# A change to a kernel

A Trainium2 kernel in raw Bass. Each change is traced through the code before it is run; then its result is given, and at the end why.

## The inputs

From the reference program:

~~~python
kernel_name = 'mk_macaron_d1_jaxref_r8_58b2b0'
~~~

The reference program's inputs, by name, type and shape:

~~~text
L0_attn_x: float32 [32, 256, 128]
L0_attn_Wq: float32 [128, 128]
L0_attn_bq: float32 [128]
L0_attn_Wk: float32 [128, 128]
L0_attn_bk: float32 [128]
L0_attn_Wv: float32 [128, 128]
L0_attn_bv: float32 [128]
L0_attn_gamma: float32 [128]
L0_attn_beta: float32 [128]
L0_ffn_k0: bool [256, 512]
L0_ffn_k1: bool [512, 512]
L0_ffn_k2: bool [512, 128]
L0_ffn_s0: float32 []
L0_ffn_s1: float32 []
L0_ffn_s2: float32 []
~~~

## The kernel

This version passes the check below. Parts that the changes do not touch are left out, as marked.

~~~python
import numpy as np
from contextlib import ExitStack
import concourse.bass as bass
from concourse import mybir
from concourse.alu_op_type import AluOpType as ALU
F32 = mybir.dt.float32
F16 = mybir.dt.float16
U8 = mybir.dt.uint8
ACT = mybir.ActivationFunctionType
AX = mybir.AxisListType
RMAX = bass.bass_isa.ReduceOp.max
P = 128
SEQ = 256
TILE = 512
TT = TILE // P
HEADS, HD = 16, 8
GROUPS, LANES = 4, 4
ROWS = 32
PARTS = 3
SLOTS = PARTS + 1
CTX_ROWS = ROWS // 2
V_COLS = ROWS + CTX_ROWS
UNITS = 32
PAIRS = UNITS // 2
HALF = 16
HB = 8
MAXES = HB // 2
HIDDEN = 512
KC = HIDDEN // P
EPS = 1e-5
XN_SCALE = 2.0 ** 8
W0_UNIT = 0.5
W1_UNIT = 2.0 ** -8
Q_MAX = 2.0 ** 13
M_UNIT = 2.0 ** -14
FFN_OUT = 0.5 * 2 * 2 / (XN_SCALE * W0_UNIT / 2 * W1_UNIT)
PIECES = 16
PACE_ZERO = {5 + piece: piece for piece in range(PIECES)}
PACE_ALONE = {8 + piece * 23 // 15: piece for piece in range(PIECES)}
PACE_LAST = {3 + piece: piece for piece in range(PIECES)}
MISC = [("CT0", 7), ("LNT", 9), ("Q", 12), ("K", 14), ("CT1", 23), ("V", 29)]
AT = dict(MISC)
AT_ZERO = {"LNT": 2, "Q": 4, "K": 6, "V": 8}
AT_OWN_LAST = {"CT0": 7, "CT1": 19}
AT_LAST = {"CT0": 3, "CT1": 9}
AT_CONTEXT = {0: (0, 1), 3: (2,), 4: (3,), 16: (4, 5), 19: (6,), 20: (7,)}
AT_CONTEXT_EARLY = {0: (0, 1), 3: (2,), 5: (3,), 7: (4,), 8: (5,), 13: (6,), 16: (7,)}
AT_CONTEXT_OWN = (21, 25, 29)
AT_CONTEXT_LAST = (0, 3, 5, 7, 8)
AT_MAX = (10, 19, 26, 3)
AT_MAX_EARLY = (10, 17, 25, 2)
PREP_USES = ("LNT", "Q", "K", "V")
Z_USES = 10
Q_SPREADS = PARTS + 1
SPREADS = Q_SPREADS + PARTS
SPREADS_FIRST = 4
PROBS = 6
WARM_UP = 16
AT_STATS_A, AT_STATS_B, AT_STATS_PREP = (3, 6), (23, 27), (19, 26)
AT_STATS_A_ALONE, AT_STATS_B_ZERO, AT_STATS_PREP_ZERO = (3, 4), (28, 29), (25, 31)
AT_STATS_NEXT_A, AT_STATS_NEXT_A_LAST = 27, 15
AT_STATS_TAIL, AT_STATS_TAIL_EARLY, AT_STATS_TAIL_LAST = (11, 28), (11, 22), (8, 11)
FFN_IN = {2: 0, 3: 1, 4: 2, 5: 3}
FFN_MID = tuple((6 + n, 2 * n, 2 * n + 2) for n in range(8))
FFN_MID_DONE = {7: 0, 9: 1, 11: 2, 13: 3}
FFN_OUT_AT = {14: (0, 1), 15: (2, 3)}
FFN_RESIDUAL = 15
class Iteration:
    def __init__(self, t, par, cur=True, prev=True, prep=True, ffn_a=None, ffn_b=None,
                 next_a=None, next_b=None, misc_base=None, pace=None, own_contexts=False):
        self.t, self.par, self.cur, self.prev, self.prep = t, par, cur, prev, prep
        self.ffn_a, self.ffn_b = ffn_a, ffn_b
        self.pace = pace
        self.next_a, self.next_b = next_a, next_b
        self.own_contexts = own_contexts
        self.stats_a = cur and ffn_a is not None
        names = [n for n, _ in MISC if
                 (n in PREP_USES and prep) or (n in ("CT0", "CT1") and prev)]
        self.misc = {n: misc_base + i for i, n in enumerate(names)}
def macaron_layer(nc, x, wq, bq, wk, bk, wv, bv, gamma, beta, k0, k1, k2, s0, s1, s2, out):
    tokens = x.shape[0] * x.shape[1]
    TILES = tokens // TILE
    x_flat = x.rearrange("n s d -> (n s d)")
    out_flat = out.rearrange("n s d -> (n s d)")
    with ExitStack() as ctx:
        def sb(name, shape, dt=F32):
            return ctx.enter_context(nc.sbuf_tensor(name, shape, dt))
        def bank(name):
            return ctx.enter_context(nc.psum_tensor(name, [P, TILE], F32))
        def sem(name):
            return ctx.enter_context(nc.semaphore(name))
        ident = sb("ident", [P, P])
        ident16 = sb("ident16", [P, P], F16)
        lane_order = sb("lane_order", [P, P])
        k0_raw = sb("k0_raw", [P, 2, HIDDEN], U8)
        k1_raw = sb("k1_raw", [P, KC, HIDDEN], U8)
        k2_raw = sb("k2_raw", [P, KC, P], U8)
        w0 = sb("w0", [P, HIDDEN], F16)
        w0_diff = sb("w0_diff", [P, HIDDEN], F16)
        w1 = sb("w1", [P, KC, HIDDEN], F16)
        w2 = sb("w2", [P, KC, P], F16)
        s_raw = sb("s_raw", [P, 3])
        s_sign = sb("s_sign", [P, 2])
        s_tmp = sb("s_tmp", [P, 4])
        w0_scale = sb("w0_scale", [P, 1])
        w1_scale = sb("w1_scale", [P, 2])
        ffn_scale = sb("ffn_scale", [P, 1])
        w_raw = sb("w_raw", [P, 3, P])
        w_sq = sb("w_sq", [P, 3, P])
        w_fit = sb("w_fit", [P, 3, P])
        b_raw = sb("b_raw", [P, 3])
        b_abs = sb("b_abs", [P, 3])
        b_fit = sb("b_fit", [P, 3])
        w_norm = sb("w_norm", [P, 3])
        w_bound = sb("w_bound", [P, 3])
        w_most = sb("w_most", [P, 3])
        w_inv = sb("w_inv", [P, 3])
        w_factor = sb("w_factor", [P, 3])
        score_tmp = sb("score_tmp", [P, 1])
        score_scale = sb("score_scale", [P, 1])
        v_unscale = sb("v_unscale", [P, 1])
        wt_hi = sb("wt_hi", [P, 3, P], F16)
        wt_lo = sb("wt_lo", [P, 3, P], F16)
        gamma_b = sb("gamma_b", [P, P])
        beta_b = sb("beta_b", [P, P])
        bv_b = sb("bv_b", [P, P])
        minus_half = sb("minus_half", [P, TT])
        plus_half = sb("plus_half", [P, 3])
        eps = sb("eps", [P, TT])
        x0 = sb("x0", [P, TT, P])
        x1 = [sb(f"x1_{i}", [P, TT, P]) for i in range(2)]
        x2 = [sb(f"x2_{i}", [P, TT, P]) for i in range(2)]
        x3 = sb("x3", [P, TT, P])
        ffn_bn = sb("ffn_bn", [P, TT, 6])
        ffn_mv = sb("ffn_mv", [P, TT, 2])
        ffn_xc = sb("ffn_xc", [P, TT, P])
        ffn_ve = sb("ffn_ve", [P, TT])
        ffn_rs = sb("ffn_rs", [P, TT])
        ffn_xn = sb("ffn_xn", [P, TT, P])
        ffn_hi = sb("ffn_hi", [P, 9, TILE], F16)
        ffn_lo = sb("ffn_lo", [P, 9, TILE], F16)
        att_bn = sb("att_bn", [P, TT, 6])
        att_mv = sb("att_mv", [P, TT, 2])
        att_xc = sb("att_xc", [P, TT, P])
        att_ve = sb("att_ve", [P, TT])
        att_rs = sb("att_rs", [P, TT])
        att_xn = [sb(f"att_xn{i}", [P, TT, P]) for i in range(2)]
        att_hi = sb("att_hi", [P, TILE], F16)
        att_lo = sb("att_lo", [P, TILE], F16)
        qk_hi = [sb(f"{n}_hi", [P, TILE], F16) for n in "qk"]
        qk_lo = [sb(f"{n}_lo", [P, TILE], F16) for n in "qk"]
        q_rows = [sb(f"q_rows{i}", [P, GROUPS, TILE], F16) for i in range(2)]
        k_rows = [sb(f"k_rows{i}", [P, GROUPS, TILE], F16) for i in range(2)]
        v_cols = [sb(f"v_cols{i}", [P, TT, HEADS, V_COLS]) for i in range(2)]
# ... lines 155 to 157 left out
        max_parts = sb("max_parts", [P, 2 * LANES, 2, 2], F16)
        max_rows = sb("max_rows", [4 * LANES, SEQ], F16)
        no_max = sb("no_max", [P, TILE], F16)
        probs = [sb(f"probs{i}", [P, LANES, TILE]) for i in range(PROBS)]
        ctx_t = sb("ctx_t", [P, GROUPS, SEQ])
        den = sb("den", [P, 2, HEADS])
        ctx_n = sb("ctx_n", [P, 2, P])
# ... lines 165 to 173 left out
        x1_beta = [sb(f"x1_beta{i}", [P, TT, P]) for i in range(2)]
        ps_z = [bank(f"ps_z{i}") for i in range(2)]
        ps_s = ctx.enter_context(nc.psum_tensor("ps_s", [P, 2, TILE], F32))
        ps_t = ctx.enter_context(nc.psum_tensor("ps_t", [P, 2, TILE], F32))
        ps_c = bank("ps_c")
        ps_m = bank("ps_m")
        s_ffn_in = sem("ffn_params_loaded")
# ... lines 181 to 193 left out
        f_bn, f_mv, f_rs, f_xn = sem("ffn_bn_done"), sem("ffn_mv_done"), sem("ffn_rstd_steps"), sem("ffn_xn_done")
        z_full, z_hi, z_free = sem("z_full"), sem("z_hi_made"), sem("z_free")
        a_bn, a_mv, a_rs, a_xn = sem("att_bn_done"), sem("att_mv_done"), sem("att_rstd_steps"), sem("att_xn_done")
        m_full, m_hi, m_free = sem("misc_full"), sem("misc_hi_made"), sem("misc_free")
        mt_full, mt_free = sem("max_transposed"), sem("max_copied")
        s_spread = sem("rows_spread")
        s_full, s_max = sem("scores_full"), sem("max_done")
        s_mscaled = sem("max_scaled")
        s_mparts = sem("max_parts_made")
        s_mrows = sem("max_rows_placed")
# ... lines 204 to 211 left out
        T = TILES
        def first_ffn(tile):
            return tile if tile <= 3 else 2 * tile - 4
        def second_ffn(tile):
            return 2 * tile + 5 if tile <= T - 5 else T + tile
        def full(t, r):
            return Iteration(t, r, ffn_a=second_ffn(t - 2), ffn_b=first_ffn(t + 2),
                             next_b=first_ffn(t + 3) if t + 3 < T else None, misc_base=6 * t + 2)
        head = [Iteration(0, 0, prev=False, ffn_b=2, next_b=3, misc_base=4, pace=PACE_ZERO),
                Iteration(1, 1, ffn_b=3, next_b=4, misc_base=8)]
        LOOP_FROM, LOOP_TO = 2, TILES - 2
        tail = [Iteration(T - 2, 0, ffn_a=second_ffn(T - 4), misc_base=6 * (T - 2) + 2, pace=PACE_ALONE),
                Iteration(T - 1, 1, prep=False, ffn_a=second_ffn(T - 3), next_a=second_ffn(T - 2),
                          misc_base=6 * (T - 1) + 2, pace=PACE_ALONE, own_contexts=True),
                Iteration(T, 0, cur=False, prep=False, ffn_a=second_ffn(T - 2),
                          next_a=second_ffn(T - 1), misc_base=6 * (T - 1) + 4, pace=PACE_LAST)]
        LAST_FFN = second_ffn(T - 1)
        assert LAST_FFN == 2 * T - 1
        assert (LOOP_TO - LOOP_FROM) % 2 == 0 and LOOP_FROM % 2 == 0
        def run(eng, steps):
            for it in head:
                steps(it)
            for t in range(LOOP_FROM, LOOP_TO):
                steps(full(t, t % 2))
            for it in tail:
                steps(it)
        CONST_IDENT, CONST_NORM = 4, 10
        SETD_W0, SETD_FFN, SETD_SQUARES, SETD_BOUND, SETD_FIT, SETD_ALL = 7, 11, 13, 15, 19, 24
        AT_WT, AT_WT_HI, AT_WT_LO = 11, 12, 13
        FIRST = {3: "LNT", 4: "Q", 5: "K", 6: "V"}
        def at(it, name):
            if not it.cur:
                return AT_LAST[name]
            if it.own_contexts:
                return AT_OWN_LAST[name]
            return (AT if it.prev else AT_ZERO)[name]
        def at_max(it):
            return AT_MAX_EARLY if it.own_contexts else AT_MAX
        def at_max_last(it):
            return at_max(it)[3] if it.cur else 1
        def at_tails(it):
            return (AT_STATS_TAIL_LAST if not it.cur else AT_STATS_TAIL_EARLY if it.own_contexts
                    else AT_STATS_TAIL)
        def at_stats_a(it):
            return AT_STATS_A_ALONE if it.pace else AT_STATS_A
        def at_stats_b(it):
            return AT_STATS_B if it.prev else AT_STATS_B_ZERO
        def at_stats_prep(it):
            return AT_STATS_PREP if it.prev else AT_STATS_PREP_ZERO
        def ffn_work(it, s):
            if it.pace:
                f = it.ffn_b if it.ffn_a is None else it.ffn_a
                return [(f, it.ffn_b is None, it.pace[s])] if s in it.pace else []
            if 0 <= s < HALF and it.ffn_b is not None:
                return [(it.ffn_b, False, s)]
            if s >= HALF and it.ffn_a is not None:
                return [(it.ffn_a, True, s - HALF)]
            return []
        def softmax_pairs(it, s):
            if not it.cur:
                return it.t - 1, 1 - it.par, (HALF // 2 + s,) if s < HALF // 2 else ()
            if s % 2:
                return it.t, it.par, ()
            if s < HALF:
                return it.t - 1, 1 - it.par, ((s + HALF) // 2,) if it.prev else ()
            return it.t, it.par, ((s - HALF) // 2,)
        def contexts(it, s):
            if not it.cur:
                return it.t - 1, 1 - it.par, (AT_CONTEXT_LAST.index(s) + 3,) if s in AT_CONTEXT_LAST else ()
            if it.own_contexts and s in AT_CONTEXT_OWN:
                return it.t, it.par, (AT_CONTEXT_OWN.index(s),)
            when = AT_CONTEXT_EARLY if it.own_contexts else AT_CONTEXT
            return it.t - 1, 1 - it.par, when.get(s, ()) if it.prev else ()
        def pair_of(p):
            return p // (PAIRS // 2), p // 2 % GROUPS, 2 * (p % 2)
        def softmax_lane(p):
            return 2 - 2 * (p % 2)
        def at_least(eng, s, n):
            if not isinstance(n, int) or n > 0:
                eng.wait_ge(s, n)
        block = ctx.enter_context(nc.Block())
        @block.sync
        def _(sp):
            def start_of(t):
                return t * (TILE * P) if isinstance(t, int) else sp.snap(t * (TILE * P))
            def tile_rows(flat, start):
                return flat[bass.ds(start, TILE * P)].rearrange("(b p a d) -> p b a d", b=2, p=P, a=2)
            def load_x(start):
                sp.dma_start(x0[:].rearrange("p (b a) d -> p b a d", b=2), tile_rows(x_flat, start)).then_inc(s_x0, 16)
            def store_x3(start):
                sp.dma_start(tile_rows(out_flat, start), x3[:].rearrange("p (b a) d -> p b a d", b=2)).then_inc(s_out, 16)
            def spread(par, lo, hi):
                for n in range(lo, hi):
                    if n < Q_SPREADS:
                        src = (qk_hi[0], qk_hi[0], qk_lo[0], no_max)[n]
                        sp.dma_start(q_rows[par][n::SLOTS, :, :], src[:]).then_inc(s_spread, 16)
                    else:
                        part = n - Q_SPREADS
                        sp.dma_start(k_rows[par][part::SLOTS, :, :],
                                     (qk_lo if part == 1 else qk_hi)[1][:]).then_inc(s_spread, 16)
            def place_max(t, par, hb):
                sp.wait_ge(mt_free, 4 * t + hb + 1)
                b, g0 = hb // 2, 2 * (hb % 2)
                sp.dma_start(q_rows[par][PARTS::ROWS // 2, g0:g0 + 2, b * SEQ:(b + 1) * SEQ],
                             max_rows[:]).then_inc(s_mrows, 16)
            load_x(start_of(0))
# ... lines 318 to 326 left out
            for dst, src in ((gamma_b, gamma), (beta_b, beta), (bv_b, bv)):
                sp.dma_start(dst[:], src.partition_broadcast(P)).then_inc(s_norm_in, 16)
            sp.wait_ge(z_free, Z_USES)
            load_x(start_of(2))
            sp.wait_ge(m_free, 2)
# ... lines 332 to 334 left out
            def steps(it):
                t, par = it.t, it.par
                if t - 1 >= 2:
                    start = start_of(t - 3)
                    sp.wait_ge(z_free, Z_USES * (second_ffn(t - 3) + 1))
                    store_x3(start)
                if it.prev:
                    place_max(t - 1, 1 - par, 3)
                if it.cur and it.prev:
                    place_max(t, par, 0)
                if not it.prev:
                    sp.wait_ge(m_free, it.misc["K"] + 1)
                    spread(1 - par, 0, SPREADS)
                    place_max(t, par, 0)
                if it.next_b is not None:
                    start = start_of(t + 3)
                    sp.wait_ge(z_free, Z_USES * (it.ffn_b + 1))
                    load_x(start)
                if it.prep and it.prev:
                    sp.wait_ge(m_free, it.misc["K"] + 1)
                    sp.wait_ge(t_full, PAIRS * t + 1)
                    spread(1 - par, 0, SPREADS_FIRST)
                if it.cur:
                    place_max(t, par, 1)
                if it.prep and it.prev:
                    spread(1 - par, SPREADS_FIRST, SPREADS)
                if it.cur:
                    place_max(t, par, 2)
                if not it.cur:
                    start = start_of(t - 2)
                    sp.wait_ge(z_free, Z_USES * (it.ffn_a + 1))
                    store_x3(start)
            run(sp, steps)
            sp.wait_ge(z_free, Z_USES * (LAST_FFN + 1))
            store_x3(start_of(TILES - 1))
            sp.wait_ge(s_out, 16 * TILES)
        @block.gpsimd
        def _(pool):
            g = nc.gpsimd
            g.memset(ident[:], 0.0).then_inc(s_const, 1)
            g.memset(ident16[:], 0.0).then_inc(s_const, 1)
            pool.wait_ge(s_const, 2)
            for m in (ident, ident16):
                g.affine_select(out=m[:], in_=m[:], compare_op=ALU.not_equal, fill=1.0, base=0,
                                pattern=[[-1, P]], channel_multiplier=1).then_inc(s_const, 1)
# ... lines 380 to 390 left out
            def normalize(dst, src, mv, xc, ve, rs, n, steps_done, k, done):
                shape = [P, n, P]
                g.tensor_tensor(ve[:], mv[:, :, 1], eps[:, 0:n], ALU.add).then_inc(steps_done, 1)
                g.tensor_tensor(xc[:], src, mv[:, :, 0:1].broadcast_to(shape), ALU.subtract)
                pool.wait_ge(steps_done, k + 1)
                g.tensor_tensor(rs[:], ve[:], minus_half[:, 0:n], ALU.pow).then_inc(steps_done, 1)
                pool.wait_ge(steps_done, k + 2)
                g.tensor_tensor(dst, xc[:], rs[:].unsqueeze(2).broadcast_to(shape), ALU.mult).then_inc(done, 1)
            def ffn_norm(f, src):
                at_least(pool, z_full, Z_USES * f - (Z_USES - 1))
                pool.wait_ge(f_mv, f + 1)
                normalize(ffn_xn[:], src[:], ffn_mv, ffn_xc, ffn_ve, ffn_rs, TT, f_rs, 2 * f, f_xn)
            def att_norm(t, par):
                pool.wait_ge(a_mv, t + 1)
                normalize(att_xn[par][:], x1[par][:], att_mv, att_xc, att_ve, att_rs, TT, a_rs, 2 * t, a_xn)
            def split_max(t, hb):
                n = 4 * t + hb
                pool.wait_ge(s_max, MAXES * (n + 1))
                at_least(pool, mt_full, n)
                g.tensor_tensor(max_scaled[:], row_max[hb % 2][:], max_unit[:], ALU.mult)
                g.tensor_tensor(max_parts[:, :, 0, :], row_max[hb % 2][:], max_unit[:], ALU.mult).then_inc(s_mscaled, 1)
                pool.wait_ge(s_mscaled, n + 1)
                g.tensor_tensor(max_parts[:, :, 1, :], max_scaled[:], max_parts[:, :, 0, :],
                                ALU.subtract).then_inc(s_mparts, 1)
            def tail_y(t, b, par, use):
                pool.wait_ge(s_base, t + 1)
                pool.wait_ge(m_free, use + 1)
                g.tensor_tensor(att_y[:], ctx_n[:], xn_bv[par][:, 2 * b:2 * b + 2, :], ALU.add).then_inc(s_y, 1)
            def tail_norm(t, b, par):
                n = 2 * t + b
                pool.wait_ge(t_mv, n + 1)
                normalize(tail_n[:], att_y[:], tail_mv, tail_xc, tail_ve, tail_rs, 2, t_rs, 2 * n, t_n)
                pool.wait_ge(t_n, 2 * n + 1)
                g.tensor_tensor(tail_g[:], tail_n[:], gamma_b[:].unsqueeze(1).broadcast_to([P, 2, P]),
                                ALU.mult).then_inc(t_n, 1)
                pool.wait_ge(t_n, 2 * n + 2)
                g.tensor_tensor(x2[par][:, 2 * b:2 * b + 2, :], tail_g[:], x1_beta[par][:, 2 * b:2 * b + 2, :],
                                ALU.add).then_inc(s_x2, 1)
            def tail_base(t, par):
                at_least(pool, s_x2, 2 * (t - 1))
                g.tensor_tensor(x1_beta[par][:], x1[par][:], beta_b[:].unsqueeze(1).broadcast_to([P, TT, P]), ALU.add)
                g.tensor_tensor(xn_bv[par][:], att_xn[par][:], bv_b[:].unsqueeze(1).broadcast_to([P, TT, P]),
                                ALU.add).then_inc(s_base, 1)
            pool.wait_ge(s_const, CONST_NORM)
# ... lines 435 to 446 left out
            def steps(it):
                t, par = it.t, it.par
                if it.prev:
                    split_max(t - 1, 3)
                alone = it.pace and it.stats_a
                if alone:
                    ffn_norm(it.ffn_a, x2[par])
                if it.prep:
                    att_norm(t + 1, 1 - par)
                if not it.prev:
                    ffn_norm(it.ffn_b, x0)
                if it.cur:
                    tail_base(t, par)
                if it.stats_a and not alone:
                    ffn_norm(it.ffn_a, x2[par])
                if it.cur:
                    split_max(t, 0)
                if it.prev:
                    tail_y(t - 1, 0, 1 - par, it.misc["CT0"])
                    tail_norm(t - 1, 0, 1 - par)
                if it.cur:
                    split_max(t, 1)
                    if not it.own_contexts:
                        split_max(t, 2)
                if it.prev:
                    tail_y(t - 1, 1, 1 - par, it.misc["CT1"])
                if it.next_b is not None:
                    ffn_norm(it.next_b, x0)
                if it.prev:
                    tail_norm(t - 1, 1, 1 - par)
                if it.own_contexts:
                    split_max(t, 2)
                if it.next_a is not None:
                    ffn_norm(it.next_a, x2[1 - par])
            run(pool, steps)
        @block.tensor
        def _(pe):
            def bank_of(use):
                return ps_z[use % 2]
            def ffn_transpose(f):
                at_least(pe, z_free, Z_USES * f - 1)
                pe.wait_ge(f_xn, f + 1)
                for i in range(TT):
                    last = pe.transpose(bank_of(0)[:, i * P:(i + 1) * P], ffn_xn[:, i, :], ident[:])
                last.then_inc(z_full, 1)
            def ffn_in(f, m):
                pe.wait_ge(z_free, Z_USES * f + 1 + max(0, m - 1))
                o = bank_of(1 + m)
                pe.matmul(o[:], w0[:, m * P:(m + 1) * P], ffn_hi[:, 0, :], start=True, stop=False)
                pe.matmul(o[:], w0[:, m * P:(m + 1) * P], ffn_lo[:, 0, :], start=False, stop=True).then_inc(z_full, 1)
            def ffn_mid(f, n):
                m, k = n // KC, n % KC
                o = bank_of(5 + m)
                pe.wait_ge(z_free, Z_USES * f + max(2 + k, 4 + m))
                w = w1[:, k, m * P:(m + 1) * P]
                pe.matmul(o[:], w, ffn_hi[:, 1 + k, :], start=(k == 0), stop=False)
                last = pe.matmul(o[:], w, ffn_lo[:, 1 + k, :], start=False, stop=(k == KC - 1))
                if k == KC - 1:
                    last.then_inc(z_full, 1)
            def ffn_out(f, i, k):
                o = bank_of(9)[:, i * P:(i + 1) * P]
                if i == 0:
                    pe.wait_ge(z_free, Z_USES * f + max(6 + k, 8))
                pe.matmul(o, ffn_hi[:, 5 + k, i * P:(i + 1) * P], w2[:, k, :], start=(i == 0 and k == 0),
                          stop=False)
                last = pe.matmul(o, ffn_lo[:, 5 + k, i * P:(i + 1) * P], w2[:, k, :], start=False,
                                 stop=(i == TT - 1 and k == KC - 1))
                if i == TT - 1 and k == KC - 1:
                    last.then_inc(z_full, 1)
            def ffn_piece(f, s):
                if s == 0:
                    ffn_transpose(f)
                elif s in FFN_IN:
                    ffn_in(f, FFN_IN[s])
                for at, lo, hi in FFN_MID:
                    if s == at:
                        for n in range(lo, hi):
                            ffn_mid(f, n)
                for k in FFN_OUT_AT.get(s, ()):
                    for i in range(TT):
                        ffn_out(f, i, k)
            pairs_done, uses_done, last_max = [0], [0], {"c": 0, "m": 0}
            def misc_wait(use):
                at_least(pe, m_free, use)
                at_least(pe, mt_free, last_max["m"])
                uses_done[0] = use + 1
            def att_transpose(t, par, use):
                misc_wait(use)
                pe.wait_ge(a_xn, t + 1)
                for i in range(TT):
                    last = pe.transpose(ps_m[:, i * P:(i + 1) * P], att_xn[par][:, i, :], ident[:])
                last.then_inc(m_full, 1)
            def project(w, use):
                misc_wait(use)
                n = 0
                for ww in (wt_hi, wt_lo):
                    for xx in (att_hi, att_lo):
                        last = pe.matmul(ps_m[:], ww[:, w, :], xx[:], start=(n == 0), stop=(n == 3))
                        n += 1
                last.then_inc(m_full, 1)
            def project_v(use):
                misc_wait(use)
                for i in range(TT):
                    n = 0
                    for xx in (att_hi, att_lo):
                        for ww in (wt_hi, wt_lo):
                            last = pe.matmul(ps_m[:, i * P:(i + 1) * P], xx[:, i * P:(i + 1) * P], ww[:, 2, :],
                                             start=(n == 0), stop=(n == 3))
                            n += 1
                last.then_inc(m_full, 1)
            def scores_wait(t, p):
                n = PAIRS * t + p
                if p == 0:
                    pe.wait_ge(s_spread, 16 * SPREADS * (t + 1))
                at_least(pe, s_max, n)
            def scores(par, p, i, a):
                b, g, j = pair_of(p)
                r = slice(ROWS * (j + i), ROWS * (j + i + 1))
                c = b * SEQ + a * P
                return pe.matmul(ps_s[:, i, a * SEQ:(a + 1) * SEQ], q_rows[par][r, g, c:c + P],
                                 k_rows[par][r, g, b * SEQ:(b + 1) * SEQ], start=True, stop=True)
            def shifted_wait(t, p):
                if p % (HB // 2) == 0:
                    pe.wait_ge(s_mrows, 16 * (4 * t + p // (HB // 2) + 1))
                at_least(pe, s_exp, PAIRS * t + p)
            def shifted(par, p, i, a):
                b, g, _ = pair_of(p)
                j = softmax_lane(p) + i
                r = slice(ROWS * j, ROWS * (j + 1))
                c = b * SEQ + a * P
                return pe.matmul(ps_t[:, i, a * SEQ:(a + 1) * SEQ], k_rows[par][r, g, c:c + P],
                                 q_rows[par][r, g, b * SEQ:(b + 1) * SEQ], start=True, stop=True)
            def lanes(it, s):
                tile, parity, pairs = softmax_pairs(it, s)
                first = it.cur and s % 2 == 0
                if first:
                    scores_wait(it.t, s // 2)
                for p in pairs:
                    shifted_wait(tile, p)
                for a in range(2):
                    for i in range(2):
                        if first:
                            last = scores(it.par, s // 2, i, a)
                            if (a, i) == (1, 1):
                                last.then_inc(s_full, 1)
                    for i in range(2):
                        for p in pairs:
                            last = shifted(parity, p, i, a)
                            if (a, i) == (1, 1):
                                last.then_inc(t_full, 1)
            def context(t, par, grp):
                b, g = grp // GROUPS, grp % GROUPS
                n = 2 * GROUPS * t + grp
                pe.wait_ge(s_exp, 2 * n + 2)
                if g % 2 == 0:
                    at_least(pe, c_free, pairs_done[0])
                    at_least(pe, mt_free, last_max["c"])
                for a in range(2):
                    v = v_cols[par][:, 2 * b + a].rearrange("p h c -> p (h c)")
                    for j in range(LANES):
                        col = V_COLS * (2 * LANES * (g // 2) + 2 * j + g % 2) - CTX_ROWS * (g % 2)
                        last = pe.matmul(ps_c[ROWS * j:ROWS * (j + 1), 0:SEQ], v[:, col:col + ROWS],
                                         probs[n % PROBS][:, j, a * SEQ:(a + 1) * SEQ],
                                         start=(a == 0 and g % 2 == 0), stop=(a == 1 and g % 2 == 1))
                last.then_inc(c_full, 1)
                pairs_done[0] = GROUPS * t + (grp + 1) // 2
            def context_transpose(t, b, use):
                misc_wait(use)
                pe.wait_ge(c_free, GROUPS * t + 2 * (b + 1))
                for a in range(2):
                    for pair in range(2):
                        c = (2 * a + pair) * P
                        last = pe.transpose(ps_m[:, c:c + P], ctx_t[:, 2 * b + pair, a * P:(a + 1) * P], ident[:])
                last.then_inc(m_full, 1)
            def max_transpose(t, hb):
                if hb % 2:
                    at_least(pe, m_free, uses_done[0])
                    o = ps_m
                else:
                    at_least(pe, c_free, pairs_done[0])
                    o = ps_c
                at_least(pe, mt_free, 4 * t + hb)
                pe.wait_ge(s_mparts, 4 * t + hb + 1)
                for a in range(2):
                    last = pe.transpose(o[:].bitcast(F16)[0:4 * LANES, 2 * SEQ + a * P:2 * SEQ + (a + 1) * P],
                                        max_parts[:, a * LANES:(a + 1) * LANES].rearrange("p j c g -> p (j c g)"),
                                        ident16[:])
                last.then_inc(mt_full, 1)
                last_max["m" if hb % 2 else "c"] = 4 * t + hb + 1
            def project_weights():
                pe.wait_ge(s_setd, SETD_FIT)
                for i, order in enumerate((lane_order, lane_order, ident)):
                    pe.matmul(ps_c[:, i * P:(i + 1) * P], w_fit[:, i, :], order[:], start=True, stop=True)
                for i in range(2):
                    last = pe.matmul(ps_c[:, 3 * P + i:3 * P + i + 1], lane_order[:], b_raw[:, i:i + 1],
                                     start=True, stop=True)
                last.then_inc(s_wt, 1)
            pe.wait_ge(s_const, CONST_NORM)
            for i in range(WARM_UP):
                pe.matmul(ps_s[:, 0, :], ident16[:], ident16[:].unsqueeze(1).broadcast_to([P, TT, P]), start=True, stop=True)
            for s in range(16):
                if s == 1:
                    pe.wait_ge(s_setd, SETD_FFN)
                elif s == FFN_MID[0][0]:
                    pe.wait_ge(s_w1, 1)
                ffn_piece(0, s)
                if s == AT_WT:
                    project_weights()
            pe.wait_ge(s_setd, SETD_ALL)
            for s in range(16):
                ffn_piece(1, s)
                what = FIRST.get(s)
                if what == "LNT":
                    att_transpose(0, 0, 0)
                elif what == "Q":
                    project(0, 1)
                elif what == "K":
                    project(1, 2)
                elif what == "V":
                    project_v(3)
            def steps(it):
                t, par = it.t, it.par
                for s in range(UNITS):
                    lanes(it, s)
                    pieces = [(f, piece) for f, _, piece in ffn_work(it, s)]
                    for f, piece in pieces:
                        if piece == 0:
                            ffn_piece(f, piece)
                    tile, parity, groups = contexts(it, s)
                    for g in groups:
                        context(tile, parity, g)
                    if it.prev and s == at_max_last(it):
                        max_transpose(t - 1, 3)
                    if it.cur and s in at_max(it)[:3]:
                        max_transpose(t, at_max(it).index(s))
                    for f, piece in pieces:
                        if piece:
                            ffn_piece(f, piece)
                    if it.prev:
                        for b in range(2):
                            if s == at(it, f"CT{b}"):
                                context_transpose(t - 1, b, it.misc[f"CT{b}"])
                    if it.prep:
                        if s == at(it, "LNT"):
                            att_transpose(t + 1, 1 - par, it.misc["LNT"])
                        if s == at(it, "Q"):
                            project(0, it.misc["Q"])
                        if s == at(it, "K"):
                            project(1, it.misc["K"])
                        if s == at(it, "V"):
                            project_v(it.misc["V"])
            run(pe, steps)
            for s in range(16):
                ffn_piece(LAST_FFN, s)
        @block.scalar
        def _(act):
            a_ = nc.scalar
            def z_split(f, use):
                act.wait_ge(z_full, Z_USES * f + use + 1)
                a_.activation(ffn_hi[:, use, :], ps_z[use % 2][:], ACT.Relu if use else ACT.Copy,
                              scale=1.0 if use else XN_SCALE).then_inc(z_hi, 1)
            def ffn_piece(f, s):
                if s == 0:
                    z_split(f, 0)
                elif s in FFN_IN:
                    z_split(f, 1 + FFN_IN[s])
                elif s in FFN_MID_DONE:
                    z_split(f, 5 + FFN_MID_DONE[s])
            def att_split(use):
                act.wait_ge(m_full, use + 1)
                a_.activation(att_hi[:], ps_m[:], ACT.Copy, scale=XN_SCALE).then_inc(m_hi, 1)
            def qk_split(w, use):
                act.wait_ge(m_full, use + 1)
                a_.activation(qk_hi[w][:], ps_m[:], ACT.Identity, bias=b_fit[:, w:w + 1]).then_inc(m_hi, 1)
            def v_copy(t, par, use):
                act.wait_ge(m_full, use + 1)
                at_least(act, c_full, 2 * GROUPS * (t - 1))
                a_.activation(v_cols[par][:].rearrange("p t h c -> p (t h) c")[:, :, 0:HD],
                              ps_m[:].rearrange("p (n i) -> p n i", i=HD), ACT.Copy,
                              scale=v_unscale[:, 0:1]).then_inc(m_free, 1)
            def exps(t, p):
                grp = p // 2
                act.wait_ge(t_full, PAIRS * t + p + 1)
                n = 2 * GROUPS * t + grp
                if p % 2 == 0:
                    at_least(act, c_full, n - PROBS + 1)
                j = softmax_lane(p)
                a_.activation(probs[n % PROBS][:, j:j + 2, :], ps_t[:], ACT.Exp,
                              scale=score_scale[:, 0:1]).then_inc(s_exp, 1)
            def copy_max(t, hb):
                act.wait_ge(mt_full, 4 * t + hb + 1)
                at_least(act, s_mrows, 16 * (4 * t + hb))
                o = ps_m if hb % 2 else ps_c
                a_.activation(max_rows[:], o[:].bitcast(F16)[0:4 * LANES, 2 * SEQ:3 * SEQ], ACT.Copy).then_inc(mt_free, 1)
            def context_copy(t, grp):
                if grp % 2:
                    act.wait_ge(c_full, 2 * GROUPS * t + grp + 1)
                    a_.activation(ctx_t[:, grp // 2, :], ps_c[:, 0:SEQ], ACT.Copy).then_inc(c_free, 1)
            ffn_piece(0, 0)
            act.wait_ge(s_setd, SETD_W0)
            a_.activation(w1[:], k1_raw[:], ACT.Identity, bias=w1_scale[:, 1:2], scale=w1_scale[:, 0:1]).then_inc(s_w1, 1)
            for s in range(1, 16):
                ffn_piece(0, s)
                if s == AT_WT_HI:
                    act.wait_ge(s_wt, 1)
                    a_.activation(wt_hi[:].rearrange("p i n -> p (i n)"), ps_c[:, 0:3 * P], ACT.Copy).then_inc(s_wthi, 1)
            act.wait_ge(s_setd, SETD_ALL)
            for s in range(16):
                ffn_piece(1, s)
                what = FIRST.get(s)
                if what == "LNT":
                    att_split(0)
                elif what == "Q":
                    qk_split(0, 1)
                elif what == "K":
                    qk_split(1, 2)
                elif what == "V":
                    act.wait_ge(s_vfill[0], 2)
                    v_copy(0, 0, 3)
                elif s == 7:
                    act.wait_ge(m_free, 3)
                    act.wait_ge(s_kfill[0], 1)
                    for part in range(PARTS):
                        a_.dma_start(k_rows[0][part::SLOTS, :, :],
                                     (qk_lo if part == 1 else qk_hi)[1][:]).then_inc(s_spread, 16)
            act.wait_ge(s_vfill[1], 2)
            def steps(it):
                t, par = it.t, it.par
                for s in range(UNITS):
                    if it.prev and s - 1 == at_max_last(it):
                        copy_max(t - 1, 3)
                    if it.cur and s - 1 in at_max(it)[:3]:
                        copy_max(t, at_max(it).index(s - 1))
                    tile, _, pairs = softmax_pairs(it, s)
                    for p in pairs:
                        exps(tile, p)
                    pieces = [(f, piece) for f, _, piece in ffn_work(it, s)]
                    for f, piece in pieces:
                        if piece == 0:
                            ffn_piece(f, piece)
                    tile, _, groups = contexts(it, s)
                    for g in groups:
                        context_copy(tile, g)
                    for f, piece in pieces:
                        if piece:
                            ffn_piece(f, piece)
                    if it.prep:
                        if s == at(it, "LNT"):
                            att_split(it.misc["LNT"])
                        if s == at(it, "Q"):
                            qk_split(0, it.misc["Q"])
                        if s == at(it, "K"):
                            qk_split(1, it.misc["K"])
                        if s == at(it, "V"):
                            v_copy(t + 1, 1 - par, it.misc["V"])
# ... lines 802 to 805 left out
        def _(dve):
            v = nc.vector
            done = [0]
            def step(ins):
                done[0] += 1
                ins.then_inc(s_setd, 1)
            def so_far():
                dve.wait_ge(s_setd, done[0])
# ... lines 814 to 832 left out
            def setup_squares():
                dve.wait_ge(s_proj_in, 16 * 6)
                step(v.tensor_tensor(w_sq[:], w_raw[:], w_raw[:], ALU.mult))
                so_far()
                step(v.tensor_reduce(w_bound[:], w_sq[:], AX.X, ALU.add))
                assert done[0] == SETD_SQUARES
            def setup_bound():
                step(v.scalar_tensor_tensor(out=b_abs[:], in0=b_raw[:], scalar=-1.0, in1=b_raw[:], op0=ALU.mult, op1=ALU.max))
                so_far()
                dve.wait_ge(s_setp, 1)
                step(v.scalar_tensor_tensor(out=w_inv[:], in0=w_norm[:], scalar=float(P) ** 0.5, in1=b_abs[:],
                                            op0=ALU.mult, op1=ALU.add))
                assert done[0] == SETD_BOUND
# ... lines 846 to 858 left out
            def setup_projections():
                step(v.tensor_scalar(score_tmp[:], w_norm[:, 0:1], w_norm[:, 1:2], Q_MAX ** -2, ALU.mult, ALU.mult))
                so_far()
                step(v.tensor_scalar(score_scale[:], score_tmp[:], float(1.0 / np.sqrt(HD)), None, ALU.mult))
                step(v.tensor_scalar(v_unscale[:], w_norm[:, 2:3], 1.0 / Q_MAX, None, ALU.mult))
                dve.wait_ge(s_wthi, 1)
                step(v.tensor_tensor(b_fit[:, 0:2], ps_c[:, 3 * P:3 * P + 2], w_factor[:, 0:2], ALU.mult))
                step(v.tensor_tensor(wt_lo[:].rearrange("p i n -> p (i n)"), ps_c[:, 0:3 * P],
                                     wt_hi[:].rearrange("p i n -> p (i n)"), ALU.subtract))
                assert done[0] == SETD_ALL
                so_far()
            def stats(src, bn, n, bn_done):
                for i in range(n):
                    last = v.bn_stats(bn[:, i, :], src[:, i, :])
                last.then_inc(bn_done, 1)
            def mean_var(bn, mv, n, mv_done):
                for i in range(n):
                    last = v.bn_aggr(mv[:, i, :], bn[:, i, :])
                last.then_inc(mv_done, 1)
            def ffn_stats(src):
                stats(src, ffn_bn, TT, f_bn)
            def ffn_mean_var(f):
                mean_var(ffn_bn, ffn_mv, TT, f_mv)
            def ffn_mean_var_wait(f):
                at_least(dve, f_xn, f)
                dve.wait_ge(f_bn, f + 1)
            def z_rest(f, use):
                dve.wait_ge(z_hi, 9 * f + use + 1)
                if use:
                    v.scalar_tensor_tensor(out=ffn_lo[:, use, :], in0=ps_z[use % 2][:], scalar=0.0,
                                           in1=ffn_hi[:, use, :], op0=ALU.max, op1=ALU.subtract).then_inc(z_free, 1)
                else:
                    v.scalar_tensor_tensor(out=ffn_lo[:, 0, :], in0=ps_z[0][:], scalar=XN_SCALE,
                                           in1=ffn_hi[:, 0, :], op0=ALU.mult, op1=ALU.subtract).then_inc(z_free, 1)
            def ffn_residual(f, src, dst, stored=None, based=None):
                dve.wait_ge(z_full, Z_USES * f + Z_USES)
                if based is not None:
                    dve.wait_ge(s_base, based)
                if stored is not None:
                    at_least(dve, s_out, 16 * stored)
                v.scalar_tensor_tensor(out=dst[:].rearrange("p t d -> p (t d)"), in0=ps_z[1][:],
                                       scalar=ffn_scale[:, 0:1], in1=src[:].rearrange("p t d -> p (t d)"),
                                       op0=ALU.mult, op1=ALU.add).then_inc(z_free, 1)
            def ffn_piece(f, s, src, dst, stored=None, based=None):
                if s == 0:
                    z_rest(f, 0)
                elif s in FFN_IN:
                    z_rest(f, 1 + FFN_IN[s])
                elif s in FFN_MID_DONE:
                    z_rest(f, 5 + FFN_MID_DONE[s])
                elif s == FFN_RESIDUAL:
                    ffn_residual(f, src, dst, stored, based)
            def att_stats(par, f):
                dve.wait_ge(z_free, Z_USES * (f + 1))
                stats(x1[par], att_bn, TT, a_bn)
            def att_mean_var_wait(t):
                at_least(dve, a_xn, t)
                dve.wait_ge(a_bn, t + 1)
            def att_rest(t):
                dve.wait_ge(m_hi, 3 * t + 1)
                v.scalar_tensor_tensor(out=att_lo[:], in0=ps_m[:], scalar=XN_SCALE, in1=att_hi[:],
                                       op0=ALU.mult, op1=ALU.subtract).then_inc(m_free, 1)
            def qk_rest(t, w):
                dve.wait_ge(m_hi, 3 * t + 2 + w)
                v.scalar_tensor_tensor(out=qk_lo[w][:], in0=ps_m[:], scalar=b_fit[:, w:w + 1], in1=qk_hi[w][:],
                                       op0=ALU.add, op1=ALU.subtract).then_inc(m_free, 1)
            def row_maxima(t, p):
                b, g, j = pair_of(p)
                hb = p // (HB // 2)
                dve.wait_ge(s_full, PAIRS * t + p + 1)
                if p % (HB // 2) == 0:
                    at_least(dve, s_mparts, 4 * t + hb - 1)
                v.tensor_reduce(row_max[hb % 2][:].rearrange("p (a l) e -> p l a e", a=2)[:, j:j + 2, :, g % 2],
                                ps_s[:].rearrange("p l (a k) -> p l a k", a=2), AX.X, ALU.max).then_inc(s_max, 1)
            def contexts_by_head():
                return ps_m[:].rearrange("p (a h r) -> p a h r", a=2, r=CTX_ROWS)
            def context_den(t, b, use):
                dve.wait_ge(m_full, use + 1)
                v.reciprocal(den[:], contexts_by_head()[:, :, :, HD]).then_inc(s_den, 1)
            def context_norm(t, b):
                dve.wait_ge(s_den, 2 * t + b + 1)
                at_least(dve, s_y, 2 * t + b)
                v.tensor_tensor(ctx_n[:].rearrange("p a (h i) -> p a h i", i=HD), contexts_by_head()[:, :, :, 0:HD],
                                den[:].unsqueeze(3).broadcast_to([P, 2, HEADS, HD]), ALU.mult).then_inc(m_free, 1)
            def tail_stats(t, b):
                dve.wait_ge(s_y, 2 * t + b + 1)
                stats(att_y, tail_bn, 2, t_bn)
# ... lines 946 to 988 left out
            def steps(it):
                t, par = it.t, it.par
                for s in range(UNITS):
                    next_prep = it.ffn_b is not None
                    at_next_a = AT_STATS_NEXT_A if it.cur else AT_STATS_NEXT_A_LAST
                    tails = at_tails(it)
                    stats_a, stats_b, stats_prep = at_stats_a(it), at_stats_b(it), at_stats_prep(it)
                    norm_prep = next_prep and s == stats_prep[1]
                    norm_b = it.next_b is not None and s == stats_b[1]
                    norm_a = it.stats_a and s == stats_a[1]
                    norm_next_a = it.next_a is not None and s == at_next_a + 1
                    norm_tail = it.prev and s - 1 in tails
                    if norm_prep:
                        att_mean_var_wait(t + 2)
# ... lines 1003 to 1016 left out
                    for f, second, piece in pieces:
                        if second:
                            ffn_piece(f, piece, x2[par], x3, stored=t - 2)
                        else:
                            ffn_piece(f, piece, x0, x1[par], based=t + 1)
                    if not maxima_first and it.cur and s % 2 == 0:
                        row_maxima(t, s // 2)
                    if norm_prep:
# ... lines 1025 to 1033 left out
                    for b in range(2):
                        if it.prev and s - 1 == at(it, f"CT{b}"):
                            context_den(t - 1, b, it.misc[f"CT{b}"])
                    if it.prev:
                        for b in range(2):
                            if s - 1 == at(it, f"CT{b}"):
                                context_norm(t - 1, b)
                        if s in tails:
                            tail_stats(t - 1, tails.index(s))
                    if it.prep:
                        if s - 1 == at(it, "LNT"):
                            att_rest(t + 1)
# ... lines 1046 to 1049 left out
                    if next_prep and s == stats_prep[0]:
                        att_stats(par, it.ffn_b)
                    if it.next_b is not None and s == stats_b[0]:
                        dve.wait_ge(s_x0, 16 * (t + 3))
                        ffn_stats(x0)
                    if it.stats_a and s == stats_a[0]:
                        dve.wait_ge(s_x2, 2 * (t - 1))
                        ffn_stats(x2[par])
                    if it.next_a is not None and s == at_next_a:
                        dve.wait_ge(s_x2, 2 * t)
                        ffn_stats(x2[1 - par])
            run(dve, steps)
            for s in range(16):
                ffn_piece(LAST_FFN, s, x2[(TILES - 1) % 2], x3, stored=TILES - 1)
NAMES = ["L0_attn_x", "L0_attn_Wq", "L0_attn_bq", "L0_attn_Wk", "L0_attn_bk", "L0_attn_Wv", "L0_attn_bv",
         "L0_attn_gamma", "L0_attn_beta", "L0_ffn_k0", "L0_ffn_k1", "L0_ffn_k2", "L0_ffn_s0", "L0_ffn_s1", "L0_ffn_s2"]
def kernel(**inputs):
# ... lines 1067 to 1070 left out
    for name in NAMES:
# ... lines 1072 to 1075 left out
        args.append(nc.dram_tensor(name, a.shape, mybir.dt.from_np(a.dtype), kind="ExternalInput").ap())
    shape = inputs["L0_attn_x"].shape
    args.append(nc.dram_tensor("y", shape, F32, kind="ExternalOutput").ap())
# ... lines 1079 to 1082 left out
~~~

## The check

Each version is built for the chip and then run in the instruction-level simulator with its race detector on. The run must end, and the outputs must be finite and agree with the reference within bounds. A version can fail by a data race, a semaphore race, a deadlock, NaN or inf, wrong values, a read of memory that it has not written, or a refusal by the build. The simulator fills memory that was never written with NaN and refuses most reads of bytes that still belong to an earlier tile. The race detector takes semaphore waits and drains, with what follows from them, as order. Queue order serves between TensorE's matmuls and transposes, except in the row-tile case below; on another engine it does not order a compute instruction's write after an earlier compute instruction's read, whatever the distance. It also counts as data races, when nothing orders them, two engines on one PSUM bank and 32-partition quadrant, reads included; two matmuls from different row tiles of one tiling mode into one bank and quadrant; and two Pool instructions in which different Q7 cores both read or both write the same 16 partitions, the cores being counted from each operand's start partition. A wait on an engine's compute instruction covers its earlier compute instructions. Most reads of SBUF or PSUM bytes last written under another tensor's name are refused, padding included.

## Change 1, to the kernel above

~~~diff
--- before.py
+++ after.py
@@ -56,6 +56,8 @@
 SPREADS_FIRST = 4
 PROBS = 6
 WARM_UP = 16
+WARM_BETWEEN, WARM_ROWS, WARM_NORM, WARM_ALONE = 5, 20, 12, 8
+WARM_LAST = {0: 10, 2: 8, 4: 5, 6: 5, 14: 8}
 AT_STATS_A, AT_STATS_B, AT_STATS_PREP = (3, 6), (23, 27), (19, 26)
 AT_STATS_A_ALONE, AT_STATS_B_ZERO, AT_STATS_PREP_ZERO = (3, 4), (28, 29), (25, 31)
 AT_STATS_NEXT_A, AT_STATS_NEXT_A_LAST = 27, 15
@@ -641,9 +643,11 @@
                     last = pe.matmul(ps_c[:, 3 * P + i:3 * P + i + 1], lane_order[:], b_raw[:, i:i + 1],
                                      start=True, stop=True)
                 last.then_inc(s_wt, 1)
+            def warm(o, n, cols):
+                for i in range(n):
+                    pe.matmul(o, ident16[:], ident16[:].unsqueeze(1).broadcast_to([P, cols, P]), start=True, stop=True)
             pe.wait_ge(s_const, CONST_NORM)
-            for i in range(WARM_UP):
-                pe.matmul(ps_s[:, 0, :], ident16[:], ident16[:].unsqueeze(1).broadcast_to([P, TT, P]), start=True, stop=True)
+            warm(ps_s[:, 0, :], WARM_UP, TT)
             for s in range(16):
                 if s == 1:
                     pe.wait_ge(s_setd, SETD_FFN)
@@ -666,12 +670,24 @@
                     project_v(3)
             def steps(it):
                 t, par = it.t, it.par
+                alone = it.pace and it.stats_a
                 for s in range(UNITS):
+                    if not it.prev and s == UNITS - 10:
+                        warm(ps_c[:, 0:SEQ], WARM_ROWS, 2)
                     lanes(it, s)
+                    if not it.prev and s > UNITS - 10 and s % 2:
+                        warm(ps_c[:, 0:SEQ], WARM_BETWEEN, 2)
                     pieces = [(f, piece) for f, _, piece in ffn_work(it, s)]
                     for f, piece in pieces:
                         if piece == 0:
+                            if t == 1:
+                                warm(ps_c[:, 0:SEQ], WARM_NORM, 2)
+                            if alone:
+                                pe.wait_ge(z_free, Z_USES * f)
+                                warm(ps_z[1][:], WARM_ALONE, TT)
                             ffn_piece(f, piece)
+                            if alone and it.prep:
+                                warm(ps_z[1][:], WARM_ALONE, TT)
                     tile, parity, groups = contexts(it, s)
                     for g in groups:
                         context(tile, parity, g)
@@ -696,7 +712,10 @@
                         if s == at(it, "V"):
                             project_v(it.misc["V"])
             run(pe, steps)
+            pe.wait_ge(s_max, PAIRS * TILES)
             for s in range(16):
+                if s in WARM_LAST:
+                    warm(ps_s[:, 0, :], WARM_LAST[s], TT)
                 ffn_piece(LAST_FFN, s)
         @block.scalar
         def _(act):
~~~

### Trace

1. The hunks, in order.
- Constants: WARM_BETWEEN 5, WARM_ROWS 20, WARM_NORM 12, WARM_ALONE 8, and WARM_LAST for s = 0, 2, 4, 6, 14.
- `warm(o, n, cols)`: n matmuls of `ident16` by `ident16` broadcast to `[P, cols, P]`, start=True, no increment; the opening warm-up now calls it.
- TensorE `steps`: warms into `ps_c[:, 0:SEQ]` in iteration 0 (s = 22, odd s > 22) and iteration 1 (before piece 0); for `alone`, a wait `z_free >= Z_USES * f` and warms into `ps_z[1]` before piece 0, and after it when `it.prep`.
- Epilogue: a wait `s_max >= PAIRS * TILES`, then warms into `ps_s[:, 0, :]` between pieces of LAST_FFN.

2. Operands. cols = 2 gives 256 columns, matching `ps_c[:, 0:SEQ]`; cols = TT gives 512, one bank, matching `ps_z[1][:]` and `ps_s[:, 0, :]`. The inputs are fp16 in SBUF, the output fp32 in PSUM. `ident16` is written by the memset and `affine_select` before `pe.wait_ge(s_const, CONST_NORM)`. The opening hunk emits the same 16 matmuls as before.

3. Iteration 0, other engines on `ps_c`. The setup readers are ScalarE's `wt_hi` copy, awaited by `dve.wait_ge(s_wthi, 1)`, and VectorE's `b_fit` and `wt_lo` steps. `pe.wait_ge(s_setd, SETD_ALL)` covers all three. With prev=False, `contexts` returns nothing, so `context_copy` does not run. The remaining user is the maximum: `max_transpose(0, 0)` at s = 10 writes fp16 columns 512 to 768 of `ps_c` (bytes 1024 to 1535, partitions 0 to 15), and `copy_max(0, 0)` reads them on ScalarE at s = 11. The warm writes bytes 0 to 1023 of all 128 partitions. The Trainium skill, "PSUM — Partial Sum Buffer", states that a different address in the same bank and quadrant still collides, so an order is needed.

4. Is `copy_max(0, 0)` ordered before the s = 22 warm? At s = 16, `softmax_pairs` gives pair 0, and `shifted_wait(0, 0)` waits `s_mrows >= 16`. That increment comes from `place_max(0, 0, 0)`, issued after `sp.wait_ge(mt_free, 1)`. In addition `max_transpose(0, 1)` at s = 19 waits `mt_free >= 1` directly. Both precede s = 22, which closes it. The hb = 1 copy reads `ps_m`, another bank.

5. Odd s in iteration 0: 23, 25, 27, 29, 31. The warms at 23 and 25 fall before `max_transpose(0, 2)`. AT_MAX = (10, 19, 26, 3) puts that transpose at s = 26, with hb = 2 even, so `o = ps_c`. It increments `mt_full` to 3. ScalarE runs `copy_max(0, 2)` at the start of its s = 27 (`s - 1 in at_max(it)[:3]`): it waits `mt_full >= 3` and `s_mrows >= 32`, reads `ps_c` quadrant 0, and raises `mt_free` to 3.

6. Is the s = 27 warm ordered after that read? TensorE's waits between the s = 26 transpose and the warm:
- `max_transpose(0, 2)` itself waits `mt_free >= 2`, which is the hb = 1 copy only.
- PACE_ZERO ends at s = 20, and AT_ZERO's uses sit at s = 2 to 8, so no `ffn_piece` or `misc_wait` runs at s = 26.
- `lanes(it, 27)`: `first` is False, and `softmax_pairs` returns `()` for odd s, so there is no wait at all.
The warm's five matmuls follow the transpose directly on TensorE, while ScalarE's read is released by the transpose's own increment. No semaphore places the read before the warm, and none places it after. Both touch bank `ps_c`, partitions 0 to 31. This is an unordered pair of two engines on one bank and quadrant, present on every schedule.

7. The warms at 29 and 31. At s = 28 the pair is 6, and `shifted_wait(0, 6)` waits `s_exp >= 6`, which is `exps(0, 5)` at ScalarE's s = 26, ahead of the copy in its queue. `scores_wait(0, 14)` waits on VectorE's `s_max >= 14`; VectorE's loop is partly left out, and the printed lines give no link from it to `mt_free`. So s = 29 also shows no order. At s = 30, `s_exp >= 7` names `exps(0, 6)` at ScalarE's s = 28, after the copy, and a wait on a compute instruction covers earlier compute instructions of that engine; s = 31 is ordered.

8. Iteration 1, s = 0. `lanes` takes pair 8 of tile 0, and `shifted_wait(0, 8)` waits `s_mrows >= 16 * 3 = 48`, which follows `place_max(0, 0, 2)` and its `mt_free >= 3`. The 12 warms come next, then `context(0, 0, 0)` with start=True at a = 0, which overwrites its rows; no group is open in `ps_c` before it. ScalarE's next read waits `c_full >= 2`. This hunk holds.

9. `alone` holds for iterations T-2 and T-1 (pace set, `cur` and `ffn_a` set); iteration 0 has no `ffn_a`, and T has cur=False. PACE_ALONE puts piece 0 at s = 8. Each FFN adds 9 `z_rest` increments and one `ffn_residual` to `z_free`, so `z_free >= 10 f` means FFN f-1's residual has read `ps_z[1]`; ScalarE's reads precede through `z_hi`. At T-2, f = 2T-3 and f-1 = 2T-4 = `second_ffn(T-5)` = 2(T-5)+5 would be 2T-5, a disagreement to resolve: `second_ffn(T-4)` = T + (T-4) = 2T-4, so f = 2T-4 and f-1 = 2T-5, run in iteration T-3. The wait is met by FFN f-1's residual, which needs nothing later from TensorE. At T-1, f = 2T-3 follows 2T-4 likewise. No cycle arises. The second warm runs while piece 0's readers use `ps_z[0]`; `ffn_in(f, 0)` then starts `ps_z[1]` with start=True, and its readers wait `z_full`.

10. Epilogue. `row_maxima` increments `s_max` 16 times per tile over T tiles, so `PAIRS * TILES` is the final value and covers the last read of `ps_s`. The FFN pieces use `ps_z` only, so start=True in `ps_s` clears no open group's bits. The earlier `scores` run in another tiling mode, and they are complete behind the same wait.

11. Weighing. Steps 4, 8, 9 and 10 close on quoted waits. Step 6 does not: the s = 27 warm into `ps_c` in iteration 0 has no order against `copy_max(0, 2)` reading the same bank and quadrant. The bytes are disjoint, so values in the simulator would survive, but the detector counts the bank conflict. It comes in the first iteration, before any later place is reached. The forecast is a data race on `ps_c` between TensorE and ScalarE.

Verdict before the run: it fails with a data race (chance of passing: 7 in 100).

### Result

The version failed with a data race.

~~~text
PsumBankConflict: PSUM bank conflict (core 0): Activation READ(ps_c) and the earlier PE WRITE(ps_c) both use PSUM bank 6, partitions 0-31, and nothing orders them: the earlier instruction is PE instruction #426 and engine Activation is only synchronized with PE instructions through #421.
Prior Instruction I-2220 :  PE Matmult out=[dt.float32@ps_c_set:[[512, 128], [1, 256]]] in=[dt.float16@ident16_set:[[128, 128], [0, 2], [1, 128]], dt.float16@ident16_set:[[128, 128], [1, 128]]] start_tensor_calc=True stop_tensor_calc=True tile_size=(128, 128) tile_position=(0, 0) 
Current Instruction I-10230 : ACT Activation wait:S[max_rows_placed]>=32 out=[dt.float16@max_rows_set:[[256, 16], [1, 256]]] in=[dt.float16@ps_c_set+512:[[1024, 16], [1, 256]], 0, 1, 0] func=ActivationFunctionType.Copy  update:S[max_copied]++1
~~~

## Trying a fix

Step 6 already found this fault. The prior PE write #426 is the last of the five warms at s = 27; the Activation read, waiting `max_rows_placed` >= 32, is `copy_max(0, 2)`. PE #421 is its transpose. Step 7's s = 29 warm needs the same `mt_free` >= 3.

~~~diff
--- before.py
+++ after.py
@@ -677,4 +677,5 @@
                     lanes(it, s)
                     if not it.prev and s > UNITS - 10 and s % 2:
+                        at_least(pe, mt_free, last_max["c"])
                         warm(ps_c[:, 0:SEQ], WARM_BETWEEN, 2)
                     pieces = [(f, piece) for f, _, piece in ffn_work(it, s)]
~~~

At s = 23 and 25 the wait asks for 1; from s = 27 it asks for 3, which `copy_max(0, 2)` supplies after its read. That copy needs the s = 26 transpose and `s_mrows` >= 32 from `place_max(0, 0, 1)`, both independent of the s = 27 warm, so no cycle forms. No PSUM space or count changes. The remaining risk is a hidden second fault in the `alone` or epilogue warms, whose printed waits look sufficient. Chance of passing: 90 in 100.

The patched version passed the check.

The run confirms that the added `mt_free` wait removes the conflict in the simulator; the patched version was not run on a chip. It cures the fault: at s = 27 it supplies the missing order, and it covers s = 29 as well, where the printed lines show no other order; at s = 23, 25 and 31 earlier waits already gave it. What it gives up is the overlap of the s = 27 warms, and of what follows them on TensorE, with `copy_max(0, 2)`. The `alone` and epilogue hunks passed with the rest, and no run tested either alone.

## Why change 1 failed

The deciding rule, in the check's own terms and in the Trainium skill, "PSUM — Partial Sum Buffer", is that two engines on one bank and quadrant collide even at different addresses. Before the change, `context` wrote `ps_c` only behind `at_least(pe, mt_free, last_max["c"])`, which the new filler matmuls lacked. A chip would likely be harmed where the accesses overlap: that skill page reports `PSUM_COLLISION` and wrong read data (not run).

The trace in hindsight. Step 6 decided it, and the first run's message bears it out. Step 9 first gives f = 2T-3 for iteration T-2 and corrects it there to 2T-4. Step 7's claim about s = 29 rested partly on left-out VectorE lines, and no run settles it; the patched version makes that warm wait as well. The patched version keeps the `alone` and epilogue warms unchanged, and its pass agrees with steps 9 and 10 in the simulator only.

To carry over. When filler matmuls are added into a PSUM bank that seems idle, list every ScalarE and VectorE access to that bank and quadrant, other columns and bitcast views included, and find the wait that places each one before or after every filler.
